# A change to a kernel

A Trainium2 kernel in Tile for eight cores. Each change is traced through the code before it is run; then its result is given, and at the end why.

## The reference

~~~python
import numpy as np
import jax
import jax.numpy as jnp
def _softmax(x, axis=-1):
    return jax.nn.softmax(x, axis=axis)
def _gelu(x):
    return jax.nn.gelu(x, approximate=True)
def _silu(x):
    return jax.nn.silu(x)
def _sigmoid(x):
    return jax.nn.sigmoid(x)
def _layernorm(x, axis=-1, eps=1e-5):
    m = jnp.mean(x, axis=axis, keepdims=True)
    v = jnp.var(x, axis=axis, keepdims=True)
    return (x - m) / jnp.sqrt(v + eps)
def _scatter_add(tgt, idx, src, axis=0):
    return tgt.at[idx].add(src)
def _segment_sum(src, seg, n):
    return jax.ops.segment_sum(src, seg, n)
kernel_name = 'mk_conv_seq_d1_conv_nchw256_124839'
def setup_float32(seed: int = 0):
    np.random.seed(seed)
    _w = jnp.asarray
    def _rec_inputs():
        import jax
        import jax.numpy as jnp
        _gk = jax.random.key(0)
        x = 7.22e-05 + 1 * jax.random.normal(jax.random.fold_in(_gk, 1), (32, 256, 32, 32), jnp.float32)
        return x
    x = _rec_inputs()
    def _L0_conv_setup():
        import jax, jax.numpy as jnp
        import numpy as np
        EPS = 1e-05
        GROUPS = 8
        def group_norm(x, w, b):
            B, C, H, W = x.shape
            xg = x.reshape(B, GROUPS, C // GROUPS, H, W)
            mu = xg.mean(axis=(2, 3, 4), keepdims=True)
            var = xg.var(axis=(2, 3, 4), keepdims=True)
            xn = ((xg - mu) * jax.lax.rsqrt(var + EPS)).reshape(B, C, H, W)
            return xn * w[None, :, None, None] + b[None, :, None, None]
        key = jax.random.key(0)
        ks = jax.random.split(key, 6)
        B, C, H, W = (32, 256, 32, 32)
        x = jax.random.normal(ks[0], (B, C, H, W), dtype=jnp.float32)
        norm_w = jnp.ones((C,), dtype=jnp.float32)
        norm_b = jnp.zeros((C,), dtype=jnp.float32)
        qkv_w = jax.random.normal(ks[1], (3 * C, C), dtype=jnp.float32) * C ** (-0.5)
        proj_w = jax.random.normal(ks[2], (C, C), dtype=jnp.float32) * C ** (-0.5)
        proj_b = jnp.zeros((C,), dtype=jnp.float32)
        return {'x': x, 'norm_w': norm_w, 'norm_b': norm_b, 'qkv_w': qkv_w, 'proj_w': proj_w, 'proj_b': proj_b}
    _L0_conv_all = _L0_conv_setup()
    _L0_conv_in = {k: v for k, v in _L0_conv_all.items() if k in ('norm_w', 'norm_b', 'qkv_w', 'proj_w', 'proj_b', )}
    del _L0_conv_all
    return {
        "x": x,
        "L0_conv_norm_w": _L0_conv_in["norm_w"],
        "L0_conv_norm_b": _L0_conv_in["norm_b"],
        "L0_conv_qkv_w": _L0_conv_in["qkv_w"],
        "L0_conv_proj_w": _L0_conv_in["proj_w"],
        "L0_conv_proj_b": _L0_conv_in["proj_b"],
    }
def reference_float32(x, L0_conv_norm_w, L0_conv_norm_b, L0_conv_qkv_w, L0_conv_proj_w, L0_conv_proj_b):
    import jax
    import jax.numpy as jnp
    def _L0_conv_ref(x, norm_w, norm_b, qkv_w, proj_w, proj_b):
        import jax, jax.numpy as jnp
        import numpy as np
        EPS = 1e-05
        GROUPS = 8
        def group_norm(x, w, b):
            B, C, H, W = x.shape
            xg = x.reshape(B, GROUPS, C // GROUPS, H, W)
            mu = xg.mean(axis=(2, 3, 4), keepdims=True)
            var = xg.var(axis=(2, 3, 4), keepdims=True)
            xn = ((xg - mu) * jax.lax.rsqrt(var + EPS)).reshape(B, C, H, W)
            return xn * w[None, :, None, None] + b[None, :, None, None]
        B, C, H, W = x.shape
        N = H * W
        h = group_norm(x, norm_w, norm_b)
        qkv = jnp.einsum('oc,bchw->bohw', qkv_w, h)
        q, k, v = jnp.split(qkv, 3, axis=1)
        q = q.reshape(B, C, N).transpose(0, 2, 1)
        k = k.reshape(B, C, N)
        v = v.reshape(B, C, N).transpose(0, 2, 1)
        attn = jnp.einsum('bnc,bcm->bnm', q, k) * C ** (-0.5)
        attn = jax.nn.softmax(attn, axis=-1)
        out = jnp.einsum('bnm,bmc->bnc', attn, v)
        out = out.transpose(0, 2, 1).reshape(B, C, H, W)
        proj = jnp.einsum('oc,bchw->bohw', proj_w, out) + proj_b[None, :, None, None]
        return x + proj
    def _gn(v, G=32, eps=1e-5):
        B_, C_, H_, W_ = v.shape
        g = v.reshape(B_, G, C_ // G, H_, W_)
        m = jnp.mean(g, axis=(2, 3, 4), keepdims=True)
        s = jnp.var(g, axis=(2, 3, 4), keepdims=True)
        return ((g - m) / jnp.sqrt(s + eps)).reshape(v.shape)
    def _ln_c(v, eps=1e-6):
        m = jnp.mean(v, axis=1, keepdims=True)
        s = jnp.var(v, axis=1, keepdims=True)
        return (v - m) / jnp.sqrt(s + eps)
    def _ln_t(v, eps=1e-5):
        m = jnp.mean(v, axis=-1, keepdims=True)
        s = jnp.var(v, axis=-1, keepdims=True)
        return (v - m) / jnp.sqrt(s + eps)
    def _to_tokens(v):
        B_, C_, H_, W_ = v.shape
        return v.reshape(B_, C_, H_ * W_).transpose(0, 2, 1)
    def _from_tokens(t, like):
        B_, C_, H_, W_ = like.shape
        return t.transpose(0, 2, 1).reshape(B_, C_, H_, W_)
    x = _L0_conv_ref(x, L0_conv_norm_w, L0_conv_norm_b, L0_conv_qkv_w, L0_conv_proj_w, L0_conv_proj_b)
    return x
_drawn_inputs = setup_float32
def setup_float32(seed=0):
    import zlib
    import numpy as np
    out = dict(_drawn_inputs(seed))
    spreads = {'L0_conv_norm_w': (1.0, 0.2), 'L0_conv_norm_b': (0.0, 0.1), 'L0_conv_proj_b': (0.0, 0.1)}
    factors = {}
    for name, (base, spread) in spreads.items():
        noise = np.random.default_rng([zlib.crc32(name.encode()), seed]).standard_normal(out[name].shape)
        drawn = base * np.exp(spread * noise) if base else spread * noise
        out[name] = jnp.asarray(drawn.astype(out[name].dtype))
    for name, factor in factors.items():
        out[name] = (out[name] * factor).astype(out[name].dtype)
    return out
def setup_inputs():
    return {k: jnp.asarray(v).astype(jnp.bfloat16) for k, v in setup_float32(0).items()}
def reference(**inputs):
    out = reference_float32(**{k: v.astype(jnp.float32) for k, v in inputs.items()})
    return jax.tree.map(lambda v: v.astype(jnp.bfloat16), out)
~~~

## The kernel

This version passes the check below.

~~~python
import concourse.bass as bass
import concourse.tile as tile
from concourse import mybir
from concourse.kernels.custom_comms.operand import get_peer_info
from concourse.kernels.custom_comms.mesh import tile_mesh_allgather_device
from concourse.libnrt import ArmIdentity
BF16 = mybir.dt.bfloat16
F32 = mybir.dt.float32
I32 = mybir.dt.int32
ALU = mybir.AluOpType
ACT = mybir.ActivationFunctionType
ENG = mybir.EngineType
AX = mybir.AxisListType
NCORES = 8
C = 256
N = 1024
NIMG = 4
NH = 2
HN = N // NH
CT = 2
MT = N // 128
NS = MT // 2
EPS = 1e-5
SPLIT = (4, 5, 6, 7, 8, 9)
Z_HI = 2.0 ** 60
Z_LO = 2.0 ** -60
SPREAD = 6.8
def input_shard_spec():
    return {"x": (("core_a", "core_b", "hbm"), None, None, None)}
def _phys_of_logical():
    return {ArmIdentity(k, n=128).logical: ArmIdentity(k, n=128).pa for k in range(128)}
def kernel(tc, ins, outs):
    nc = tc.nc
    x, out = ins["x"], outs[0]
    xv = x.rearrange("b (t p) h w -> b p t (h w)", p=128)
    xd = x.rearrange("b (t p) h w -> b t p (h w)", p=128)
    ov = out.rearrange("b (t p) h w -> b p t (h w)", p=128)
    orv = out.rearrange("(r i) (t p) h w -> i t p r (h w)", p=128, i=NIMG)
    phys = _phys_of_logical()
    blocks = [(i, h, 0, HN) for i in range(NIMG - 1) for h in range(NH)]
    blocks += [(NIMG - 1, h, q0, HN // 2) for h in range(NH) for q0 in (0, HN // 2)]
    NB = len(blocks)
    chunks = [(b, 0, CT) for b in range(NB) if b not in SPLIT]
    chunks += [(b, c2, 1) for b in SPLIT for c2 in range(CT)]
    chunks.sort()
    chunk_of = {(b, c0 + cn - 1): k for k, (b, c0, cn) in enumerate(chunks)}
    with (
        tc.sbuf_pool(name="const", bufs=1) as const,
        tc.sbuf_pool(name="xs", bufs=NIMG) as xs,
        tc.sbuf_pool(name="work", bufs=2) as work,
        tc.sbuf_pool(name="small", bufs=2) as small,
        tc.psum_pool(name="ps_s", bufs=2) as ps_s,
        tc.psum_pool(name="ps_o", bufs=2) as ps_o,
        tc.psum_pool(name="ps_g", bufs=2) as ps_g,
    ):
        recv = const.tile([128, NCORES - 1, NIMG, NH, CT, HN], BF16, name="recv")
        every = const.tile([128, NCORES, 1], F32, name="every")
        bad = const.tile([128, 1], F32, name="bad")
        with (
            tc.collective(
                replica_groups=[list(range(NCORES))], shared_outs=[recv[:], every[:]],
                sems=len(chunks) + 2
            ) as cc,
            tc.manual_schedule(engines={ENG.PE, ENG.DVE, ENG.Activation, ENG.SP, ENG.Pool}),
        ):
            xt = [xs.tile([128, NH, CT, HN], BF16, name="xt") for _ in range(NIMG)]
            wqkv = const.tile([128, 6, C], BF16, name="wqkv")
            wqkv_v = ins["L0_conv_qkv_w"].rearrange("(t p) c -> p t c", p=128)
            wp = const.tile([128, CT, C], BF16, name="wp")
            vecs = const.tile([128, 3, CT], BF16, name="vecs")
            def load_x(eng, i, h):
                eng.dma_start(out=xt[i][:, h], in_=xv[i][:, :, h * HN:(h + 1) * HN])
            nc.scalar.preload_act_table_set("natural_log_exp_and_others")
            for h in range(NH):
                for ct in range(CT):
                    nc.sync.dma_start(out=xt[0][:, h, ct], in_=xv[0][:, ct, h * HN:(h + 1) * HN])
            nc.sync.dma_start(out=wqkv[:, 0:4, :], in_=wqkv_v[:, 0:4, :])
            for k, nm in enumerate(("L0_conv_norm_w", "L0_conv_norm_b", "L0_conv_proj_b")):
                nc.sync.dma_start(
                    out=vecs[:, k, :], in_=ins[nm].rearrange("(t p) -> p t", p=128))
            nc.sync.dma_start(
                out=wp[:], in_=ins["L0_conv_proj_w"].rearrange("(t p) c -> p t c", p=128))
            nc.sync.dma_start(out=wqkv[:, 4:6, :], in_=wqkv_v[:, 4:6, :])
            for i in range(1, NIMG):
                for h in range(NH):
                    load_x(nc.sync, i, h)
            ones = const.tile([128, 512], BF16, name="ones")
            nc.vector.memset(ones[:], 1.0)
            ident = const.tile([128, 128], BF16, name="ident")
            nc.gpsimd.memset(ident[:], 0.0)
            nc.gpsimd.affine_select(
                out=ident[:], in_=ident[:], compare_op=ALU.not_equal, fill=1.0, base=0,
                pattern=[[-1, 128]], channel_multiplier=1)
            gmat = const.tile([128, 128], F32, name="gmat")
            nc.vector.memset(gmat[:], 0.0)
            for g in range(4):
                nc.vector.memset(gmat[32 * g:32 * g + 32, 32 * g:32 * g + 32], 1.0 / 64.0)
            gmatb = const.tile([128, 128], BF16, name="gmatb")
            nc.vector.tensor_copy(gmatb[:], gmat[:])
            mhalf = const.tile([128, CT], F32, name="mhalf")
            nc.vector.memset(mhalf[:], -0.5)
            zlim = const.tile([128, 2], F32, name="zlim")
            nc.gpsimd.memset(zlim[:, 0:1], -Z_HI)
            nc.gpsimd.memset(zlim[:, 1:2], Z_LO)
            eps = const.tile([128, 1], F32, name="eps")
            nc.gpsimd.memset(eps[:], EPS)
            vecf = const.tile([128, 3, CT], F32, name="vecf")
            def warm(k):
                ps = ps_s.tile([128, 2, HN], F32, name="s")
                for _ in range(k):
                    nc.tensor.matmul(ps[:, 0, :], ones[:, :128], ones[:], start=True, stop=True)
            hs, gs, vs, norms = {}, {}, {}, {}
            def norm_stats(i, h, cts=range(CT)):
                if i not in norms:
                    norms[i] = {"st": small.tile([128, NH, CT, 6], F32, name="st"),
                                "mv": small.tile([128, NH, CT, 2], F32, name="mv")}
                for ct in cts:
                    nc.vector.bn_stats(norms[i]["st"][:, h, ct, :], xt[i][:, h, ct, :])
            def norm_stats_act(i, h, ct):
                mv = norms[i]["mv"]
                junk = small.tile([128, HN], BF16, name="junk")
                nc.scalar.activation(junk[:], xt[i][:, h, ct, :], ACT.Square, scale=HN ** -0.5,
                                     accum_out=mv[:, h, ct, 1:2])
                nc.scalar.activation(junk[:], xt[i][:, h, ct, :], ACT.Identity, scale=1.0 / HN,
                                     accum_out=mv[:, h, ct, 0:1])
            def norm_aggr(h, ct):
                nc.vector.bn_aggr(norms[0]["mv"][:, h, ct], norms[0]["st"][:, h, ct])
            def norm_second(h, ct):
                mv = norms[0]["mv"][:, h, ct]
                nc.vector.scalar_tensor_tensor(mv[:, 1:2], mv[:, 0:1], mv[:, 0:1], mv[:, 1:2],
                                               ALU.mult, ALU.add)
            def norm_pre(i, eng, split=False):
                st = norms[i]["st"][:].rearrange("p h t s -> p (h t) s")
                mv = norms[i]["mv"][:].rearrange("p h t s -> p (h t) s")
                for k in range(NH * CT):
                    nc.vector.bn_aggr(mv[:, k, :], st[:, k])
                sq = small.tile([128, NH * CT], F32, name="sq")
                eng.tensor_tensor(sq[:], mv[:, :, 0], mv[:, :, 0], ALU.mult)
                eng.tensor_tensor(mv[:, :, 1], mv[:, :, 1], sq[:], ALU.add)
                mv = norms[i]["mv"]
                eng.tensor_tensor(mv[:, 0], mv[:, 0], mv[:, 1], ALU.add)
                if split:
                    s3 = small.tile([128, 3, CT, 2], BF16, name="s3")
                    eng.tensor_copy(s3[:, 0], mv[:, 0])
                    for k in range(2):
                        eng.tensor_tensor(mv[:, k + 1 & 1], mv[:, k], s3[:, k], ALU.subtract)
                        eng.tensor_copy(s3[:, k + 1], mv[:, k + 1 & 1])
                    norms[i]["s3"] = s3
            def norm_mm(i, halves=1, spare=False):
                if "s3" in norms[i]:
                    ps = (ps_o.tile([128, 3, CT, 2], F32, name="po") if spare else
                          ps_g.tile([128, 3, CT, 2], F32, name="ps"))
                    nc.tensor.matmul(ps[:].rearrange("p k t s -> p (k t s)"), gmatb[:],
                                     norms[i]["s3"][:].rearrange("p k t s -> p (k t s)"),
                                     start=True, stop=True)
                    norms[i]["ps"] = ps
                    return
                ps = ps_g.tile([128, CT, 2], F32, name="ps")
                for h in range(halves):
                    nc.tensor.matmul(ps[:].rearrange("p t s -> p (t s)"), gmat[:],
                                     norms[i]["mv"][:, h].rearrange("p t s -> p (t s)"),
                                     start=h == 0, stop=h == halves - 1)
                norms[i]["ps"] = ps
            def norm_post(i, eng):
                gm = small.tile([128, CT, 2], F32, name="gm")
                if "s3" in norms[i]:
                    gm3 = small.tile([128, 3, CT, 2], F32, name="gm3")
                    nc.scalar.copy(gm3[:], norms[i]["ps"][:])
                    eng.tensor_tensor(gm[:], gm3[:, 1], gm3[:, 2], ALU.add)
                    eng.tensor_tensor(gm[:], gm[:], gm3[:, 0], ALU.add)
                else:
                    nc.scalar.copy(gm[:], norms[i]["ps"][:])
                var = small.tile([128, CT], F32, name="var")
                eng.tensor_tensor(var[:], gm[:, :, 0], gm[:, :, 0], ALU.mult)
                eng.tensor_tensor(var[:], gm[:, :, 1], var[:], ALU.subtract)
                eng.tensor_scalar(var[:], var[:], 0.0, EPS, ALU.max, ALU.add)
                rstd = small.tile([128, CT], F32, name="rstd")
                nc.gpsimd.tensor_tensor(rstd[:], var[:], mhalf[:], ALU.pow)
                ab = small.tile([128, 2, CT], F32, name="ab")
                eng.tensor_tensor(ab[:, 0], rstd[:], vecf[:, 0], ALU.mult)
                eng.tensor_tensor(ab[:, 1], gm[:, :, 0], ab[:, 0], ALU.mult)
                eng.tensor_tensor(ab[:, 1], vecf[:, 1], ab[:, 1], ALU.subtract)
                norms[i]["ab"] = ab
                hs[i] = work.tile([128, CT, N], BF16, name="h_sb")
            def norm_post_first():
                gp = norms[0]["ps"]
                var = small.tile([128, CT], F32, name="var")
                sq = small.tile([128, CT], F32, name="sqm")
                nc.scalar.activation(sq[:], gp[:, :, 0], ACT.Square)
                nc.vector.tensor_tensor(var[:], gp[:, :, 1], sq[:], ALU.subtract)
                nc.vector.tensor_scalar(var[:], var[:], 0.0, None, ALU.max)
                lnv = small.tile([128, CT], F32, name="lnv")
                nc.scalar.activation(lnv[:], var[:], ACT.Ln, bias=eps[:])
                rstd = small.tile([128, CT], F32, name="rstd")
                nc.scalar.activation(rstd[:], lnv[:], ACT.Exp, scale=-0.5)
                mw = small.tile([128, CT], F32, name="mw")
                nc.vector.scalar_tensor_tensor(mw[:], gp[:, :, 0], -1.0, vecf[:, 0], ALU.mult,
                                               ALU.mult)
                nc.vector.tensor_copy(msb[:].rearrange("p t c -> p (t c)"), mps[:])
                ab = small.tile([128, 2, CT], F32, name="ab")
                nc.vector.tensor_tensor(ab[:, 0], rstd[:], vecf[:, 0], ALU.mult)
                for ct in range(CT):
                    nc.vector.scalar_tensor_tensor(
                        ab[:, 1, ct:ct + 1], mw[:, ct:ct + 1], rstd[:, ct:ct + 1],
                        vecf[:, 1, ct:ct + 1], ALU.mult, ALU.add)
                norms[0]["ab"] = ab
                hs[0] = work.tile([128, CT, N], BF16, name="h_sb")
            def norm_apply(i, ct, halves, on_act=False):
                ab = norms[i]["ab"]
                h0, h1 = halves
                o = hs[i][:, ct, h0 * HN:h1 * HN].rearrange("p (h n) -> p h n", h=h1 - h0)
                if on_act:
                    nc.scalar.activation(o, xt[i][:, h0:h1, ct, :], ACT.Identity,
                                         scale=ab[:, 0, ct:ct + 1], bias=ab[:, 1, ct:ct + 1])
                else:
                    nc.vector.tensor_scalar(o, xt[i][:, h0:h1, ct, :], ab[:, 0, ct:ct + 1],
                                            ab[:, 1, ct:ct + 1], ALU.mult, ALU.add)
            def gproj(i, k, evac, spare=False, m=None):
                if k == 0:
                    gs[i] = work.tile([128, CT, N], BF16, name="g_sb")
                m = msb if m is None else m
                h, c2 = divmod(k, CT)
                ps = (ps_o.tile([128, 512], F32, name="po") if spare else
                      ps_g.tile([128, 512], F32, name="ps"))
                for ct in range(CT):
                    nc.tensor.matmul(ps[:], m[:, ct, c2 * 128:(c2 + 1) * 128],
                                     hs[i][:, ct, h * HN:(h + 1) * HN],
                                     start=ct == 0, stop=ct == 1)
                evac(gs[i][:, c2, h * HN:(h + 1) * HN], ps[:])
            def vproj(i, k, evac):
                if k == 0:
                    vs[i] = work.tile([128, MT, C], BF16, name="v_sb")
                ps = ps_g.tile([128, 512], F32, name="ps")
                for q in range(2):
                    mt = 2 * k + q
                    for ct in range(CT):
                        nc.tensor.matmul(ps[:, q * C:(q + 1) * C],
                                         hs[i][:, ct, mt * 128:(mt + 1) * 128],
                                         wvp[:, ct, :], start=ct == 0, stop=ct == 1)
                evac(vs[i][:, 2 * k:2 * k + 2, :].rearrange("p m c -> p (m c)"), ps[:])
            pts, pss, rzs, pzs, pos = {}, {}, {}, {}, {}
            def cols(b):
                i, h, q0, w = blocks[b]
                return i, h, slice(q0, q0 + w), w, 1024 // w
            def wide(dt, k, w, size, name):
                t = work.tile([128, size], dt, name=name)
                return t[:, :k * w].rearrange("p (k w) -> p k w", w=w)
            def scores(b, j, split=1):
                i, h, qs, w, kt = cols(b)
                if j == 0:
                    pts[b] = wide(BF16, MT, w, MT * HN, "pt")
                pt = pts[b]
                ps = ps_s.tile([128, kt, w], F32, name="s")
                for k in range(kt):
                    mt = kt * j + k
                    for ct in range(CT):
                        nc.tensor.matmul(ps[:, k, :], hs[i][:, ct, mt * 128:(mt + 1) * 128],
                                         gs[i][:, ct, h * HN + qs.start:h * HN + qs.stop],
                                         start=ct == 0, stop=ct == 1)
                n = kt // split
                for k in range(0, kt, n):
                    nc.scalar.activation(pt[:, kt * j + k:kt * j + k + n, :], ps[:, k:k + n],
                                         ACT.Exp, scale=tame[:, 0:1] if i == 0 else C ** -0.5)
            def tree(b, kt, name="s1"):
                while kt > 1:
                    kt //= 2
                    w = cols(b)[3]
                    s1 = wide(BF16, kt, w, HN, name)
                    nc.vector.tensor_tensor(s1[:], pss[b][:, 0:kt], pss[b][:, kt:2 * kt], ALU.add)
                    pss[b] = s1
            def keysum(b, j):
                w, kt = cols(b)[3:]
                pt = pts[b]
                if kt == NS:
                    first = pss.get(b)
                    pss[b] = pt[:, kt * j:kt * (j + 1)]
                    tree(b, kt, "s0" if j == 0 else "s1")
                    if j == 1:
                        both = wide(BF16, 1, w, w, "s2")
                        nc.vector.tensor_tensor(both, first[:], pss[b][:], ALU.add)
                        pss[b] = both
                    return
                if j == 1:
                    pss[b] = wide(BF16, kt, w, N, "sm")
                    nc.vector.tensor_tensor(pss[b][:], pt[:, 0:kt], pt[:, kt:2 * kt], ALU.add)
                elif j > 1:
                    nc.vector.tensor_tensor(pss[b][:], pss[b][:], pt[:, kt * j:kt * (j + 1)],
                                            ALU.add)
                if kt * (j + 1) == MT:
                    tree(b, kt)
            zbad = const.tile([128, NB + 1, 2], F32, name="zbad")
            def zcheck(b):
                pz = pzs[b]
                for k in range(2):
                    junk = small.tile([128, HN], BF16, name="zjunk")
                    nc.scalar.activation(junk[:, :pz.shape[-1]], pz[:], ACT.Relu,
                                         scale=1.0 - 2.0 * k, bias=zlim[:, k:k + 1],
                                         accum_out=zbad[:, b, k:k + 1])
            def zsum(b, more=(), check=True):
                w = cols(b)[3]
                pz = ps_g.tile([128, w], F32, name="ps")
                parts = [*more, pss[b][:, 0]]
                for k, part in enumerate(parts):
                    nc.tensor.matmul(pz[:], ones[:, :128], part, start=k == 0,
                                     stop=k == len(parts) - 1)
                lz = wide(F32, 1, w, HN, "lz")[:, 0]
                nc.scalar.activation(lz, pz[:], ACT.Ln)
                rz = wide(F32, 1, w, HN, "rz")[:, 0]
                nc.scalar.activation(rz, lz, ACT.Exp, scale=-1.0)
                rzs[b] = rz
                pzs[b] = pz
                if check:
                    zcheck(b)
            def pv(b, c2, m0, m1):
                i, h, qs, w, kt = cols(b)
                if m0 == 0:
                    pos[b, c2] = ps_o.tile([128, w], F32, name="po")
                for mt in range(m0, m1):
                    nc.tensor.matmul(pos[b, c2][:], vs[i][:, mt, c2 * 128:(c2 + 1) * 128],
                                     pts[b][:, mt, :], start=mt == 0, stop=mt == MT - 1)
            ts = {}
            def scaled(b, c2):
                w = cols(b)[3]
                last = b >= NB - 2
                t = wide(BF16 if last else F32, 1, w, w if last else HN, "tb" if last else "t")[:, 0]
                nc.vector.tensor_tensor(t, pos[b, c2][:], rzs[b], ALU.mult)
                ts[b, c2] = t
            def residual(b, c2):
                i, h, qs, w, kt = cols(b)
                t = ts[b, c2]
                o = xt[i][:, h, c2, qs]
                if b < NB - 2:
                    nc.vector.scalar_tensor_tensor(o, t, vecf[:, 2, c2:c2 + 1], o, ALU.add, ALU.add)
                else:
                    nc.vector.tensor_tensor(o, t, xpb[:, c2, qs], ALU.add)
                k = chunk_of.get((b, c2))
                if (b, c2) == (NB - 2, 0):
                    send(k, pulls=())
                elif (b, c2) == (NB - 2, 1):
                    send(k, pulls=(chunk_of[b, 0], k), before=lambda: own_store(b, 1, nc.sync))
                elif k is not None:
                    send(k)
            def finish(b, c2):
                scaled(b, c2)
                residual(b, c2)
            def own_store(b, c2, eng=nc.scalar):
                i, h, qs, w, kt = cols(b)
                eng.dma_start(out=ov[i][:, c2, h * HN + qs.start:h * HN + qs.stop],
                                    in_=xt[i][:, h, c2, qs])
            sent = cc.sems[len(chunks) + 1]
            def sends_done():
                for arm in tc.SwitchCoreId([ENG.Pool], n=128):
                    rank = arm.logical % NCORES
                    if rank != 0:
                        p = get_peer_info(arm.pa, phys[arm.logical - rank])
                        cc.wait_inc(sent, len(chunks) * bin(p.peer_dma_mask).count("1"),
                                    acquire_for_writing=[t[:] for t in xt], block_collective=True)
            def send(k, pulls=None, before=None):
                pulls = (k,) if pulls is None else pulls
                b, c0, cn = chunks[k]
                i, h, qs, w, kt = cols(b)
                cs = slice(c0, c0 + cn)
                for arm in tc.SwitchCoreId([ENG.Pool] + [ENG.SP] * (len(pulls) > 0), n=128):
                    rank = arm.logical % NCORES
                    dst = phys[arm.logical - rank]
                    if rank != 0:
                        p = get_peer_info(arm.pa, dst)
                        cc.remote_dma(
                            recv[:, rank - 1, i, h, cs, qs], xt[i][:, h, cs, qs], remote_sem=cc.sems[k],
                            local_sem=sent, pid=p.peer_pid, routing_id=p.peer_routing_id,
                            dma_engine_mask=p.peer_dma_mask)
                    elif pulls:
                        inc = sum(
                            bin(get_peer_info(phys[arm.logical + r], dst).peer_dma_mask).count("1")
                            for r in range(1, NCORES))
                        if k == 0:
                            cc.wait_entry_barrier(synchronizes=[])
                        if before:
                            before()
                        for l in pulls:
                            pull(l, inc)
            def pull(k, inc):
                b, c0, cn = chunks[k]
                i, h, qs, w, kt = cols(b)
                cs = slice(c0, c0 + cn)
                ohs = slice(h * HN + qs.start, h * HN + qs.stop)
                if b < NB - 2:
                    nc.sync.dma_start(out=ov[i][:, cs, ohs], in_=xt[i][:, h, cs, qs])
                cc.wait_inc(cc.sems[k], inc, acquire=[recv[:, :, i, h, cs, qs]])
                for c2 in range(c0, c0 + cn):
                    nc.sync.dma_start(out=orv[i, c2][:, 1:, ohs], in_=recv[:, :, i, h, c2, qs])
            act_evac = nc.scalar.copy
            dve_evac = nc.vector.tensor_copy
            warm(9)
            norm_stats(0, 0)
            norm_stats_act(0, 1, 0)
            norm_aggr(0, 0)
            norm_aggr(0, 1)
            sq = small.tile([128, CT], F32, name="sq")
            mv = norms[0]["mv"][:, 0]
            nc.gpsimd.tensor_tensor(sq[:], mv[:, :, 0], mv[:, :, 0], ALU.mult)
            nc.gpsimd.tensor_tensor(mv[:, :, 1], mv[:, :, 1], sq[:], ALU.add)
            norm_stats(0, 1, (1,))
            norm_aggr(1, 1)
            norm_second(1, 1)
            norm_mm(0, NH)
            msb = const.tile([128, CT, C], BF16, name="msb")
            mps = ps_o.tile([128, 512], F32, name="po")
            for ct in range(CT):
                for ot in range(CT):
                    nc.tensor.matmul(mps[:, ct * C:(ct + 1) * C],
                                     wqkv[:, ot, ct * 128:(ct + 1) * 128],
                                     wqkv[:, 2 + ot, :], start=ot == 0, stop=ot == 1)
            nc.vector.tensor_copy(vecf[:], vecs[:])
            norm_post_first()
            power = const.tile([128, CT], BF16, name="power")
            sqs = const.tile([128, 2, CT], F32, name="sqs")
            nc.gpsimd.tensor_tensor(sqs[:], vecf[:, 0:2], vecf[:, 0:2], ALU.mult)
            nc.gpsimd.tensor_tensor(power[:], sqs[:, 0], sqs[:, 1], ALU.add)
            wpt = const.tile([128, CT, C], BF16, name="wpt")
            pt_ = ps_g.tile([128, 1024], BF16, name="ps")
            for ot in range(CT):
                for c2 in range(CT):
                    nc.tensor.transpose(pt_[:, (2 * ot + c2) * 128:(2 * ot + c2 + 1) * 128],
                                        wp[:, c2, ot * 128:(ot + 1) * 128], ident[:])
            nc.scalar.copy(wpt[:].rearrange("p t c -> p (t c)"), pt_[:, :512])
            warm(5)
            norm_apply(0, 0, (0, 1))
            norm_apply(0, 1, (0, 1))
            norm_apply(0, 0, (1, 2), on_act=True)
            norm_apply(0, 1, (1, 2))
            m2 = const.tile([128, CT, C], BF16, name="m2")
            nc.scalar.activation(m2[:].rearrange("p t c -> p (t c)"), mps[:], ACT.Square)
            for k in range(2):
                gproj(0, k, act_evac if k % 2 else dve_evac)
            spread = ps_s.tile([128, 2, HN], F32, name="s")
            for c2 in range(CT):
                for ct in range(CT):
                    nc.tensor.matmul(spread[:, 0, c2:c2 + 1], m2[:, ct, c2 * 128:(c2 + 1) * 128],
                                     power[:, ct:ct + 1], start=ct == 0, stop=ct == 1)
            wvp = const.tile([128, CT, C], BF16, name="wvp")
            ps = ps_o.tile([128, 512], F32, name="po")
            for ct in range(CT):
                for ot in range(CT):
                    nc.tensor.matmul(ps[:, ct * C:(ct + 1) * C],
                                     wqkv[:, 4 + ot, ct * 128:(ct + 1) * 128],
                                     wpt[:, ot, :], start=ot == 0, stop=ot == 1)
            nc.scalar.copy(wvp[:].rearrange("p t c -> p (t c)"), ps[:])
            part = const.tile([128, CT], BF16, name="part")
            nc.vector.tensor_tensor(part[:], spread[:, 0, 0:CT], power[:], ALU.mult)
            gproj(0, 2, dve_evac)
            for c2 in range(CT):
                nc.tensor.matmul(spread[:, 1, 0:1], ones[:, :128], part[:, c2:c2 + 1],
                                 start=c2 == 0, stop=c2 == 1)
            tame = const.tile([128, 2], F32, name="tame")
            ratio = const.tile([128, 2], F32, name="ratio")
            nc.scalar.activation(ratio[:, 0:1], spread[:, 1, 0:1], ACT.Ln, scale=(C ** 0.5 * SPREAD) ** -2,
                                 bias=eps[:])
            nc.scalar.activation(ratio[:, 1:2], ratio[:, 0:1], ACT.Exp, scale=-0.5)
            nc.gpsimd.tensor_scalar(tame[:, 0:1], ratio[:, 1:2], 1.0, C ** -0.5, ALU.min, ALU.mult)
            nc.gpsimd.tensor_scalar(tame[:, 1:2], ratio[:, 1:2], 1.0, None, ALU.min)
            for k in range(2):
                nc.gpsimd.tensor_scalar(zbad[:, NB, k:k + 1], ratio[:, 1:2], -1.0, 1.0,
                                        ALU.mult, ALU.add)
            mtame = m2
            nc.gpsimd.tensor_scalar(mtame[:], msb[:], tame[:, 1:2], None, ALU.mult)
            gproj(0, 3, act_evac, spare=True)
            xpb = const.tile([128, CT, HN], BF16, name="xpb")
            for b in range(NB - 1):
                i, h, qs, w, kt = cols(b)
                ns = MT // kt
                nxt = i + 1
                first = h == 0 and qs.start == 0
                for j in range(ns):
                    scores(b, j)
                    if first and nxt < NIMG and b > 0 and j == 0:
                        norm_mm(nxt)
                        norm_post(nxt, nc.gpsimd)
                    s0, s1 = 4 * j // ns, 4 * (j + 1) // ns
                    for s in range(s0, s1):
                        if first:
                            vproj(i, s, act_evac)
                        elif nxt < NIMG and b > 1:
                            gproj(nxt, s, act_evac, m=mtame)
                        if b > 0:
                            c2, q = divmod(s, 2)
                            late = blocks[b - 1][3] < HN
                            if s == 1 and not late:
                                zsum(b - 1)
                            pv(b - 1, c2, q * 4, (q + 1) * 4)
                            if s == 1 and late:
                                zsum(b - 1)
                            if s == 1:
                                finish(b - 1, 0)
                        if b == 1:
                            for k in ((), (0,), (1,), (2, 3))[s]:
                                gproj(nxt, k, act_evac, m=mtame)
                    if first and nxt < NIMG:
                        if b == 0 and j < NH:
                            norm_stats(nxt, j)
                        if b == 0 and j == 1:
                            norm_pre(nxt, nc.vector, split=True)
                        if b == 0 and j == 2:
                            norm_mm(nxt, spare=True)
                            norm_post(nxt, nc.gpsimd)
                        if b > 0 and j >= 2:
                            norm_apply(nxt, j - 2, (0, NH))
                    elif not first and nxt + 1 < NIMG:
                        if j < NH:
                            norm_stats(nxt + 1, j)
                        if j == NH - 1:
                            norm_pre(nxt + 1, nc.gpsimd, split=True)
                    if b == NB - 2 and j == ns - 1:
                        scaled(b - 1, 1)
                    keysum(b, j)
                if b == 0:
                    for ct in range(CT):
                        norm_apply(nxt, ct, (0, NH))
                if b == NB - 2:
                    residual(b - 1, 1)
                elif b > 0:
                    finish(b - 1, 1)
                if b == 2:
                    for c2 in range(CT):
                        nc.gpsimd.tensor_scalar(xpb[:, c2], xt[NIMG - 1][:, NH - 1, c2],
                                                vecf[:, 2, c2:c2 + 1], None, ALU.add)
            a, b = NB - 2, NB - 1
            half = MT // 2
            scores(b, 0)
            pv(a, 0, 0, MT - 1)
            zsum(a, check=False)
            pv(a, 0, MT - 1, MT)
            keysum(b, 0)
            finish(a, 0)
            scores(b, 1, split=2)
            own_store(a, 0)
            pv(a, 1, 0, MT)
            late = wide(BF16, 2, HN // 2, N, "sm")
            nc.vector.tensor_tensor(late[:, 0], pts[b][:, half], pts[b][:, half + 1], ALU.add)
            nc.vector.tensor_tensor(late[:, 1], late[:, 0], pss[b][:, 0], ALU.add)
            pss[b] = late[:, 1:]
            finish(a, 1)
            pv(b, 0, 0, 2)
            zsum(b, [pts[b][:, m] for m in range(half + 2, MT)], check=False)
            pv(b, 0, 2, MT)
            finish(b, 0)
            own_store(b, 0)
            zcheck(a)
            pv(b, 1, 0, MT)
            finish(b, 1)
            own_store(b, 1)
            zcheck(b)
            nc.vector.tensor_reduce(bad[:], zbad[:], AX.XY, ALU.max)
            cc.remote_dma_broadcast_einops(
                every[:], bad[:], remote_sem=cc.sems[len(chunks)], repeat="R p f -> S p R f")
            sends_done()
            cc.wait_inc(cc.sems[len(chunks)], 16, acquire=[every[:]])
            flag = const.tile([128, 2], F32, name="flag")
            nc.vector.tensor_reduce(flag[:, 0:1], every[:], AX.XY, ALU.max)
            flagi = const.tile([128, 1], I32, name="flagi")
            nc.vector.tensor_scalar(flagi[:], flag[:, 0:1], 0.0, None, ALU.is_gt)
        redo = nc.values_load(flagi[0:1, 0:1], min_val=0, max_val=1,
                              skip_runtime_bounds_check_because="the result of a comparison")
        with tc.If(redo, preferred_fallthrough_block=False):
            flat = recv[:].rearrange("p a b c d e -> p (a b c d e)")
            n = NH * CT * HN
            with tc.For_i(0, NIMG) as img:
                i = 0
                norms.clear()
                xf = xs.tile([128, CT, N], BF16, name="xt")
                xt[i] = xf[:].rearrange("p c (h n) -> p h c n", h=NH)
                for ct in range(CT):
                    nc.gpsimd.dma_start(
                        out=xf[:, ct],
                        in_=xd[bass.ds(img, 1), ct].rearrange("b p n -> p (b n)"))
                for h in range(NH):
                    norm_stats(i, h)
                norm_pre(i, nc.vector)
                norm_mm(i)
                norm_post(i, nc.vector)
                for ct in range(CT):
                    norm_apply(i, ct, (0, NH))
                for k in range(4):
                    gproj(i, k, dve_evac)
                    vproj(i, k, act_evac)
                with tc.For_i(0, N, 128) as q0:
                    qs = bass.ds(q0, 128)
                    ps = ps_s.tile([128, 2, HN], F32, name="s")
                    for k in range(2):
                        for ct in range(CT):
                            nc.tensor.matmul(ps[:, k, :], gs[i][:, ct, qs],
                                             hs[i][:, ct, k * HN:(k + 1) * HN],
                                             start=ct == 0, stop=ct == 1)
                    mx = small.tile([128, 4], F32, name="mx")
                    nc.vector.tensor_reduce(mx[:, 0:1], ps[:], AX.XY, ALU.max)
                    nc.vector.tensor_scalar(mx[:, 1:2], mx[:, 0:1], -(C ** -0.5), None, ALU.mult)
                    p_sb = work.tile([128, N], BF16, name="sm")
                    nc.scalar.activation(p_sb[:], ps[:].rearrange("p k q -> p (k q)"), ACT.Exp,
                                         scale=C ** -0.5, bias=mx[:, 1:2], accum_out=mx[:, 2:3])
                    nc.vector.reciprocal(mx[:, 3:4], mx[:, 2:3])
                    nc.vector.tensor_scalar(p_sb[:], p_sb[:], mx[:, 3:4], None, ALU.mult)
                    pt_ = ps_g.tile([128, N], BF16, name="ps")
                    for mt in range(MT):
                        nc.tensor.transpose(pt_[:, mt * 128:(mt + 1) * 128],
                                            p_sb[:, mt * 128:(mt + 1) * 128], ident[:])
                    pt = wide(BF16, MT, 128, MT * HN, "pt")
                    nc.scalar.copy(pt.rearrange("p m q -> p (m q)"), pt_[:])
                    po = ps_o.tile([128, CT, 128], F32, name="po")
                    for c2 in range(CT):
                        for mt in range(MT):
                            nc.tensor.matmul(po[:, c2], vs[i][:, mt, c2 * 128:(c2 + 1) * 128],
                                             pt[:, mt, :], start=mt == 0, stop=mt == MT - 1)
                        nc.vector.scalar_tensor_tensor(
                            xf[:, c2, qs], po[:, c2], vecf[:, 2, c2:c2 + 1], xf[:, c2, qs],
                            ALU.add, ALU.add)
                nc.gpsimd.tensor_copy(flat[:, bass.ds(img * n, n)],
                                      xf[:].rearrange("p c n -> p (c n)"))
            for i in range(NIMG):
                a = NIMG * n + (i % 3) * NCORES * n
                got = flat[:, a:a + NCORES * n].rearrange("p (r f) -> p r f", r=NCORES)
                tile_mesh_allgather_device(
                    tc, got, flat[:, i * n:(i + 1) * n], "R p f -> S p R f",
                    replica_groups=[list(range(NCORES))])
                got = got.rearrange("p r (c n) -> p r c n", c=CT)
                for c2 in range(CT):
                    nc.gpsimd.dma_start(out=orv[i, c2], in_=got[:, :, c2])
~~~

## The check

Each version is built for the chip and then run in the instruction-level simulator with its race detector on. The run must end, and the outputs must be finite and agree with the reference within bounds. A version can fail by a data race, a semaphore race, a deadlock, NaN or inf, wrong values, a read of memory that it has not written, or a refusal by the build. The simulator fills memory that was never written with NaN and refuses most reads of bytes that still belong to an earlier tile. Tile gives a tile its slot at its first write; tiles of one tag take their slots in the order in which the code first writes them, while other ready work may be reordered; a deadlock over slots is found when the kernel is built.

## Change 1, to the kernel above

~~~diff
--- before.py
+++ after.py
@@ -404,6 +404,7 @@
             norm_aggr(1, 1)
             norm_second(1, 1)
             norm_mm(0, NH)
+            nc.vector.tensor_scalar(wqkv[:, 0:2], wqkv[:, 0:2], 8.0, None, ALU.mult)
             msb = const.tile([128, CT, C], BF16, name="msb")
             mps = ps_o.tile([128, 512], F32, name="po")
             for ct in range(CT):
@@ -564,6 +565,7 @@
         with tc.If(redo, preferred_fallthrough_block=False):
             flat = recv[:].rearrange("p a b c d e -> p (a b c d e)")
             n = NH * CT * HN
+            nc.vector.tensor_scalar(msb[:], msb[:], 1.0 / 8.0, None, ALU.mult)
             with tc.For_i(0, NIMG) as img:
                 i = 0
                 norms.clear()
~~~

### Trace

1. The diff, hunk by hunk.
   - Hunk 1 adds a VectorE in-place multiply by 8 on `wqkv[:, 0:2]`, bf16 [128, 2, 256], before the `mps` matmuls.
   - Hunk 2 adds a VectorE in-place multiply by 1/8 on `msb`, bf16 [128, 2, 256], inside `tc.If`, ahead of the image loop.
   - No new tile, tag, bank or semaphore appears.

2. Is the first multiply ordered? `wqkv[:, 0:4]` is written by one `nc.sync.dma_start`. The multiply reads and writes blocks 0 and 1, then the matmuls read `wqkv[:, ot, ...]`, ot 0 and 1, as the stationary operand. All are tile accesses, so the RAW edges DMA → VectorE → TensorE are generated. The load of `4:6` and the moving operand `wqkv[:, 2 + ot]` touch other blocks. On VectorE it follows `norm_second(1, 1)` and precedes the `vecf` copy; it waits for a DMA only, so no cycle forms. Operands are SBUF bf16 and the immediate is fp32: legal.

3. What carries the factor 8? `mps` holds M = Wq^T Wk times 8. `msb` is its bf16 copy and `m2` its square, 64 times larger. Powers of two are exact in bf16. `wvp` uses `wqkv[:, 4 + ot]`, so V is unscaled.

4. What does the guard compute? Entries of the two weights have variance 1/256, so the sum of M² over 256 × 256 is about 256. `power` is w² + b², about 1.083 + 0.01, so `spread` was about 256 × 1.19 = 305, root 17.5. The limit is 16 × 6.8 = 108.8, ratio about 6.2, tamed to 1. Now the root is about 140 and `ratio[:, 1:2]` is about 0.78.

5. Consequence for the fast path: `tame` is about 0.78 × 1/16 for image 0, and `mtame` carries 0.78 for the others. Scores get standard deviation near 6.8 instead of 1.1. The stored fast outputs are therefore wrong. The question becomes whether they stay.

6. Are they finite? Exponents of five or six deviations are near 40; fp32 and bf16 overflow near 88. Z is positive and large, so Ln and Exp(-Ln) remain finite. `zcheck` sums are finite too.

7. Does the flag rise? `zbad[:, NB, k]` = 1 - 0.78 = 0.22. The reduction to `bad` takes the maximum, the broadcast fills `every`, and `is_gt` gives 1. Raising it needs `spread` × 64 above 108.8² = 11837, that is 185 before scaling; 305 clears that. Every core reduces the same eight values, so all enter `tc.If` together.

8. What does the redo use? `gproj(i, k, dve_evac)` has `m=None`, hence `msb`. Hunk 2 divides it once, outside `tc.For_i`, so four trips do not compound it. The result is exactly the original bf16 M. The Exp there uses `scale=C ** -0.5` with a max subtraction: the reference softmax. `mtame` is a separate tile (`m2`) and is not used.

9. Does anything else in the redo depend on scaled weights? Statistics come from freshly loaded `xf`; `norm_pre` without split adds both halves, `norm_mm` uses `gmat` of 1/64 with `halves=1`: 32 channels × 2 halves, a mean. V uses `wvp`. `norms.clear()` drops the old `st` and `mv` tiles, and `norm_pre` without split keeps off the `s3` route.

10. Slots: `xf` takes tag "xt", four slots held by the old images. Their remote sends are covered by `sends_done()` with `acquire_for_writing` of every `xt`; rank 0's local DMAs are tracked. Tags "pt" (MT × HN) and "sm" (N) match their earlier sizes. PSUM: `ps` two banks, `pt_` 2 KiB, `po` 1 KiB each fit.

11. Gather bounds: n = 2048; `recv` holds 28n per partition. `a` is 4n, 12n, 20n, then 4n again; the last ends at 28n. Staging covers 0 to 4n. For image 0 on the core, rank 0's earlier reads of `recv` by sync DMAs are tracked. The inside of `tile_mesh_allgather_device`, which orders peers' writes and reuse of 4n for image 3, is not printed.

12. Are all wrong outputs replaced? `orv[i, c2]` is written for i 0..3, c2 0..1 and all eight r, covering the whole of `out`; the WAW with the fast stores is on the same DRAM tensor and tracked.

13. Weighing: the change forces the fallback and removes the factor there. The riskiest access is the in-place `msb` write, closed by its place before the loop and its exact 1/8. Remaining exposure is the now-executed fallback, mainly the unseen gather. The forecast is that the outputs come right through the redo.

Verdict before the run: it passes the check (chance of passing: 77 in 100).

### Result

The version passed the check.

## Why change 1 passed

A near version gave wrong values:

~~~text
AssertionError: relative error 6.121197e-01 > 2e-2
assert 0.6121197276700494 < 0.02
~~~

From that version to this one:

~~~diff
--- before.py
+++ after.py
@@ -405,5 +405,5 @@
             norm_second(1, 1)
             norm_mm(0, NH)
-            nc.vector.tensor_scalar(wqkv[:, 0:2], wqkv[:, 0:2], 4.0, None, ALU.mult)
+            nc.vector.tensor_scalar(wqkv[:, 0:2], wqkv[:, 0:2], 8.0, None, ALU.mult)
             msb = const.tile([128, CT, C], BF16, name="msb")
             mps = ps_o.tile([128, 512], F32, name="po")
@@ -566,5 +566,5 @@
             flat = recv[:].rearrange("p a b c d e -> p (a b c d e)")
             n = NH * CT * HN
-            nc.vector.tensor_scalar(msb[:], msb[:], 1.0 / 4.0, None, ALU.mult)
+            nc.vector.tensor_scalar(msb[:], msb[:], 1.0 / 8.0, None, ALU.mult)
             with tc.For_i(0, NIMG) as img:
                 i = 0
~~~

It holds because the enlarged product trips the kernel's own guard. `mps` carries Wq^T Wk times 8, so the root of the spread sum rises from about 17.5 to about 140, above 16 × 6.8 = 108.8. `ratio[:, 1:2]` is then about 0.78, and the `zbad[:, NB, k:k + 1]` write of one minus the ratio gives about 0.22. The `ALU.is_gt` test against 0.0 sets the redo on all cores. The redo rewrites all of `out` from `msb`, divided by 8 once before the image loop, with `scale=C ** -0.5` and a max subtraction.

The easiest place to break was that threshold. With 4.0 the root is about 70, the ratio about 1.55, `tame[:, 1:2]` is capped at 1 and the guard value is about -0.55. The `zcheck` limits are 2^60 and 2^-60; scores of deviation about 4.4 evidently stayed within them. The redo cannot have run: its exact 1/4 on `msb` would have restored the same product from which the passing version recomputes right outputs. The outputs kept a softmax of scores four times too large, with relative error 0.612 against 0.02.

The deciding rule comes from the code: the repair sits only under `tc.If(redo, ...)`. The message gives only the size of the error.

The trace in hindsight. The forecast was right, and step 7 decided it: its bound of 185 on the unscaled sum recounts as 11837 / 64 = 184.96, and about 305 exceeds it. At factor 4 the bound would be 11837 / 16, about 740, which 305 does not reach; that agrees with the near run. Step 4's inputs are estimates from the distributions, not from the actual values. Step 11 left `tile_mesh_allgather_device` open as unprinted; the pass settles, for the simulator, that the redo and its four gathers end with right values and no reported race. The chip was not run.

To carry over. When an edit scales data on a fast path and undoes the scale only in a guarded fallback, compute the guard's value at that exact factor: the fallback must be certain to run, and an in-place undo on data kept across its loops' trips must execute once, outside the loops.
